# A change to a kernel

A Trainium2 kernel in raw Bass. Each change is traced through the code before it is run; then its result is given, and at the end why.

## The inputs

The reference program's inputs, by name, type and shape:

~~~text
x: float32 [128, 64, 256]
adj: int32 [128, 64, 64]
L0_gnn_W_proj: float32 [256, 256]
L0_gnn_W_att: float32 [8, 64]
L0_gnn_b_att: float32 [8]
L1_gnn_attn_w: float32 [3, 512]
L1_gnn_attn_b: float32 [3]
L1_gnn_W1: float32 [3, 256, 1024]
L1_gnn_b1: float32 [3, 1024]
L1_gnn_W2: float32 [3, 1024, 256]
L1_gnn_b2: float32 [3, 256]
L1_gnn_g1: float32 [3, 256]
L1_gnn_beta1: float32 [3, 256]
L1_gnn_g2: float32 [3, 256]
L1_gnn_beta2: float32 [3, 256]
~~~

## The kernel

This version passes the check below. Parts that the changes do not touch are left out, as marked.

~~~python
from contextlib import ExitStack
import concourse.bass as bass
from concourse import mybir
F32 = mybir.dt.float32
F32R = mybir.dt.float32r
I32 = mybir.dt.int32
ALU = mybir.AluOpType
ACT = mybir.ActivationFunctionType
AX = mybir.AxisListType.X
P = 128
NEG = -1e30
SLOPE = 0.2
EPS = 1e-5
def at_least(eng, sem, value):
    if not isinstance(value, int) or value > 0:
        eng.wait_ge(sem, value)
def pause(eng, sem, value, own):
    if not isinstance(value, int) or value > 0:
        eng.wait_ge(sem, value)
        eng.sem_inc(own, 1)
class Steps:
    def __init__(self, eng, sem, per):
        self.eng, self.sem, self.per, self.base, self.k = eng, sem, per, 0, 0
    def unit(self, n):
        assert self.k in (0, self.per), self.k
        self.base, self.k = n * self.per, 0
    def done(self, instruction):
        self.k += 1
        instruction.then_inc(self.sem, 1)
    def wait(self):
        self.eng.wait_ge(self.sem, self.base + self.k)
def graph_net(nc, x, adj, w_proj, w_att, b_att, attn_w, attn_b, w1, b1, w2, b2, g1, beta1, g2, beta2, out):
    B, N, D = x.shape
    H, K2 = w_att.shape
    HK = K2 // 2
    L, _, F = w1.shape
    NT = B * N // P
    GPT = P // N
    KD = D // P
    CF = F // P
    TG = 4
    NG = NT // TG
    TOK = TG * P
    QG = 4
    LAPS = NG // QG
    SLOTS = L * QG
    WC = D + 2 * H
    HC = HK + 1
    RING = 2
# ... lines 50 to 52 left out
    res_d = nc.dram_tensor("first_block_out", (P, NT, D), F32, kind="Internal").ap()
    act_d = nc.dram_tensor("second_block_in", (P, NT, D), F32, kind="Internal").ap()
    def row(ap, n):
        return ap.rearrange("(a n) -> a n", a=1).broadcast_to([P, n])
    ctx = ExitStack()
    with ctx:
        def sb(name, shape, dt=F32, where=None):
            return (where or ctx).enter_context(nc.sbuf_tensor(name, shape, dt))
        def sem(name):
            return ctx.enter_context(nc.semaphore(name))
        bank = [ctx.enter_context(nc.psum_tensor(f"bank{i}", [P, 512], F32)) for i in range(8)]
        ident = sb("ident", [P, P])
        node_of = sb("node_of", [P, N])
        same_graph = sb("same_graph", [P, P])
        minus_half = sb("minus_half", [P, TG])
# ... lines 68 to 77 left out
        with setup:
# ... lines 79 to 91 left out
            JOBS = [(l, which) for l in range(L) for which in (1, 2)]
            blk = setup.enter_context(nc.Block())
            @blk.sync
            def _(sp):
                with nc.allow_non_contiguous_dma(reason="small columns"):
                    for k in range(KD):
                        sp.dma_start(wcat[:, k, 0:D], w_proj[k * P:(k + 1) * P, :]).then_inc(s_cat, 16)
                    for i in range(2):
                        sp.dma_start(watt_row[:, i], w_att[:, i * HK:(i + 1) * HK].rearrange("(a h) k -> a h k", a=1)
                                     .broadcast_to([P, H, HK])).then_inc(s_cat, 16)
                    sp.dma_start(b1_raw[:], b1.rearrange("l (c p) -> p l c", p=P)).then_inc(s_col, 16)
                    sp.dma_start(g1_col[:], g1.rearrange("l (c p) -> p l c", p=P)).then_inc(s_col, 16)
                    sp.dma_start(beta1_col[:], beta1.rearrange("l (c p) -> p l c", p=P)).then_inc(s_col, 16)
                    for n, (l, which) in enumerate(JOBS):
                        if n >= 2:
                            sp.wait_ge(s_lo, n - 1 + 1)
                        if which == 1:
                            sp.dma_start(stage[:, n % 2, :].rearrange("p (c f) -> p c f", c=KD),
                                         w1[l].rearrange("(c p) f -> p c f", p=P)).then_inc(s_w[n % 2], 16)
                        else:
                            sp.dma_start(stage[:, n % 2, :].rearrange("p (c d) -> p c d", c=CF),
                                         w2[l].rearrange("(c p) d -> p c d", p=P)).then_inc(s_w[n % 2], 16)
            @blk.gpsimd
            def _(pool):
                pool.memset(ident[:], 0.0).then_inc(s_fill, 1)
                pool.memset(node_of[:], 0.0).then_inc(s_fill, 1)
                pool.memset(minus_half[:], -0.5).then_inc(s_const, 1)
                pool.wait_ge(s_fill, 2)
                pool.affine_select(out=ident[:], in_=ident[:], compare_op=ALU.not_equal, fill=1.0, base=0,
                                   pattern=[[-1, P]], channel_multiplier=1).then_inc(s_const, 1)
                pool.affine_select(out=node_of[:], in_=node_of[:], compare_op=ALU.not_equal, fill=1.0, base=0,
                                   pattern=[[-1, N]], channel_multiplier=1).then_inc(s_fill, 1)
                pool.wait_ge(s_fill, 3)
                pool.affine_select(out=node_of[:], in_=node_of[:], compare_op=ALU.not_equal, fill=1.0, base=-N,
                                   pattern=[[-1, N]], channel_multiplier=1).then_inc(s_const, 1)
                with nc.allow_non_contiguous_dma(reason="broadcast rows"):
                    for l in range(L):
                        for dst, src in ((g1_row, g1), (c1_row, beta1), (g2_row, g2), (beta2_row, beta2), (b2_row, b2)):
                            pool.dma_start(dst[:, l, :], row(src[l], D)).then_inc(s_rows, 16)
                        pool.dma_start(att_row[:, l].rearrange("p a d -> p (a d)"), row(attn_w[l], 2 * D)).then_inc(s_rows, 16)
                    pool.dma_start(attb_row[:], row(attn_b, L)).then_inc(s_rows, 16)
                    pool.dma_start(batt_row[:], row(b_att, H)).then_inc(s_rows, 16)
                pool.wait_ge(s_rows, 16 * (6 * L + 2))
                pool.tensor_tensor(c1_row[:], c1_row[:], b2_row[:], ALU.add).then_inc(s_const, 1)
            @blk.tensor
            def _(pe):
                pe.wait_ge(s_col, 48)
                for l in range(L):
                    n = 2 * l
                    pe.wait_ge(s_w[0], 16 * (l + 1))
                    for c in range(CF):
                        for k in range(KD):
                            mm = pe.matmul(bank[0][:, l * CF + c:l * CF + c + 1],
                                           stage[:, n % 2, k * F + c * P:k * F + (c + 1) * P], beta1_col[:, l, k:k + 1],
                                           start=(k == 0), stop=(k == KD - 1))
                    mm.then_inc(s_bias, 1)
            @blk.scalar
            def _(act):
                act.wait_ge(s_su, 2 * KD * 2)
                act.copy(wcat_hi[:], wcat[:]).then_inc(s_hi, 1)
                for n, (l, which) in enumerate(JOBS):
                    if which == 1:
                        act.wait_ge(s_scaled, (l + 1) * KD)
                        act.copy(w1_hi[:, l].rearrange("p c f -> p (c f)"), stage[:, n % 2, :]).then_inc(s_hi, 1)
                    else:
                        act.wait_ge(s_w[1], 16 * (l + 1))
                        act.copy(w2_hi[:, l].rearrange("p c f -> p (c f)"), stage[:, n % 2, :]).then_inc(s_hi, 1)
            @blk.vector
            def _(dve):
                dve.memset(same_graph[:], 0.0).then_inc(s_same, 1)
                dve.wait_ge(s_same, 1)
                for g in range(GPT):
                    dve.memset(same_graph[g * N:(g + 1) * N, g * N:(g + 1) * N], 1.0).then_inc(s_same, 1)
                dve.wait_ge(s_cat, 16 * (KD + 2))
                done = 0
                for k in range(KD):
                    for i in range(2):
                        if done:
                            dve.wait_ge(s_su, done)
                        dve.tensor_tensor(prod[:], wcat[:, k, 0:D].rearrange("p (h k) -> p h k", h=H), watt_row[:, i],
                                          ALU.mult).then_inc(s_su, 1)
                        dve.wait_ge(s_su, done + 1)
                        dve.tensor_reduce(wcat[:, k, D + i * H:D + (i + 1) * H], prod[:], AX, ALU.add).then_inc(s_su, 1)
                        done += 2
                dve.wait_ge(s_hi, 1)
                dve.tensor_tensor(wcat_lo[:], wcat[:], wcat_hi[:].bitcast(F32), ALU.subtract).then_inc(s_lo, 1)
                dve.wait_ge(s_col, 48)
                for n, (l, which) in enumerate(JOBS):
                    if which == 1:
                        dve.wait_ge(s_bias, l + 1)
                        dve.tensor_tensor(b1_col[:, l], bank[0][:, l * CF:(l + 1) * CF], b1_raw[:, l], ALU.add).then_inc(s_b1, 1)
                        for k in range(KD):
                            w = stage[:, n % 2, k * F:(k + 1) * F]
                            dve.tensor_scalar(w, w, g1_col[:, l, k:k + 1], None, ALU.mult).then_inc(s_scaled, 1)
                        dve.wait_ge(s_scaled, (l + 1) * KD)
                        hi, lo = w1_hi, w1_lo
                    else:
                        hi, lo = w2_hi, w2_lo
                    dve.wait_ge(s_hi, n + 2)
                    dve.tensor_tensor(lo[:, l].rearrange("p c f -> p (c f)"), stage[:, n % 2, :],
                                      hi[:, l].rearrange("p c f -> p (c f)").bitcast(F32), ALU.subtract).then_inc(s_lo, 1)
                dve.wait_ge(s_lo, len(JOBS) + 1)
        first = ExitStack()
        with first:
            XR = 16
            xin = sb("xin", [P, XR, D], where=first)
            adjin = sb("adjin", [P, XR, N], I32, where=first)
            hrelu = sb("hrelu", [P, 2, D], where=first)
            hT_hi, hT_lo = (sb(n, [P, 2, D], F32R, where=first) for n in ("hT_hi", "hT_lo"))
            xh = sb("xh", [P, 4, H, HC], where=first)
            a_src = sb("a_src", [P, 2, H], where=first)
            a_dst = sb("a_dst", [P, 2, H], where=first)
            dst_diag = sb("dst_diag", [P, H, N], where=first)
            no_edge = sb("no_edge", [P, N], where=first)
            masked, scored, leaky, shifted = (sb(n, [P, H, N], where=first) for n in ("masked", "scored", "leaky", "shifted"))
            top, top_s, top_l = (sb(n, [P, H], where=first) for n in ("top", "top_s", "top_l"))
# ... lines 208 to 211 left out
            x_res = sb("x_res", [P, 8, D], where=first)
            x_act = sb("x_act", [P, 8, D], where=first)
            stats = sb("stats", [P, 2, 6], where=first)
            mv = sb("mv", [P, 4, 2], where=first)
            rstd = sb("rstd", [P, 4, 1], where=first)
            nmr = sb("nmr", [P, 4, 1], where=first)
            mv2, rstd2, nmr2 = (sb(n, [P, 4, k], where=first) for n, k in (("mv2", 2), ("rstd2", 1), ("nmr2", 1)))
            vare, vare2 = (sb(n, [P, 4, 1], where=first) for n in ("vare", "vare2"))
# ... lines 220 to 229 left out
            HEAD, LAG = 12, 7
            def steps(eng, step):
                for tau in range(HEAD):
                    step(tau, tau)
                with eng.Fori(HEAD // 4, NT // 4) as i:
                    for t in range(4):
                        step(i * 4 + t, t)
                for tau in range(NT, NT + LAG):
                    step(tau, tau)
            def has(T):
                return not isinstance(T, int) or 0 <= T < NT
            @blk.sync
            def _(sp):
                def load_group(g, part):
                    pause(sp, q_ld, 32 * g, q_own_sp)
                    sp.dma_start(xin[:, part * 4:part * 4 + 4, :], x_v[:, bass.ts(g, 4), :]).then_inc(q_ld, 16)
                    sp.dma_start(adjin[:, part * 4:part * 4 + 4, :], adj_v[:, bass.ts(g, 4), :]).then_inc(q_ld, 16)
                def store_group(g, half):
                    pause(sp, q_res, 4 * g + 4, q_own_sp)
                    pause(sp, q_act, 4 * g + 4, q_own_sp)
                    pause(sp, q_st, 32 * g, q_own_sp)
                    sp.dma_start(res_d[:, bass.ts(g, 4), :], x_res[:, half * 4:half * 4 + 4, :]).then_inc(q_st, 16)
                    sp.dma_start(act_d[:, bass.ts(g, 4), :], x_act[:, half * 4:half * 4 + 4, :]).then_inc(q_st, 16)
                for g in range(4):
                    load_group(g, g)
                with sp.Fori(0, NG // 4 - 1) as i:
                    for part in range(4):
                        store_group(i * 4 + part, part % 2)
                        load_group(i * 4 + (part + 4), part)
                for g in range(NG - 4, NG):
                    store_group(g, g % 2)
                sp.wait_ge(q_st, 32 * NG)
            @blk.tensor
            def _(pe):
                def step(tau, t):
                    T, r = tau - 6, (t - 6)
                    if has(T):
                        pe.wait_ge(q_ev, 2 * T + 2)
                        pe.wait_ge(q_xh, T + 1)
                        at_least(pe, q_res, T)
                        for h in range(H):
                            mm = pe.matmul(bank[7][:, h * HC:(h + 1) * HC], weights_T[:, r % 2, h, :],
                                           xh[:, r % 4, h, :], start=True, stop=True)
                        mm.then_inc(q_ag, 1)
                    T, r = tau - 5, (t - 5)
                    if has(T):
                        pe.wait_ge(q_e, 2 * T + 2)
                        at_least(pe, q_ev, 2 * T)
                        for h in range(H):
                            mm = pe.transpose(bank[5 + h // 4][:, (h % 4) * P:(h % 4 + 1) * P], weights[:, h, :], ident[:])
                        mm.then_inc(q_wt, 1)
                    T, r = tau - 4, (t - 4)
                    if has(T):
                        pe.wait_ge(q_diag, T + 1)
                        at_least(pe, q_msk, T)
                        pe.matmul(bank[4][:], same_graph[:], dst_diag[:].rearrange("p h j -> p (h j)"),
                                  start=True, stop=True).then_inc(q_bc, 1)
                    T, r = tau - 3, (t - 3)
                    if has(T):
                        pe.wait_ge(q_lo, T + 1)
                        at_least(pe, q_xh, T - 1)
                        at_least(pe, q_asd, 2 * (T - 1))
                        for k in range(KD):
                            for p, (a, w) in enumerate(((hT_hi, wcat_hi), (hT_hi, wcat_lo), (hT_lo, wcat_hi))):
                                mm = pe.matmul(bank[2 + r % 2][:, 0:WC], a[:, r % 2, k * P:(k + 1) * P], w[:, k, :],
                                               start=(k == 0 and p == 0), stop=(k == KD - 1 and p == 2))
                        mm.then_inc(q_xp, 1)
                    T, r = tau - 2, (t - 2)
                    if has(T):
                        pe.wait_ge(q_h, T + 1)
                        at_least(pe, q_lo, T - 1)
                        for k in range(KD):
                            mm = pe.transpose(bank[r % 2][:, k * P:(k + 1) * P], hrelu[:, r % 2, k * P:(k + 1) * P], ident[:])
                        mm.then_inc(q_tr, 1)
                steps(pe, step)
            @blk.scalar
            def _(act):
                def step(tau, t):
                    T, r = tau - 7, (t - 7)
                    if has(T):
                        act.wait_ge(q_nmr2, T + 1)
                        if r % 4 == 0:
                            at_least(act, q_st, 8 * (T - 4))
                        act.activation(x_act[:, T % 8, :],
                                       x_res[:, T % 8, :], ACT.Relu,
                                       bias=nmr2[:, r % 4, :], scale=rstd2[:, r % 4, :]).then_inc(q_act, 1)
                    T, r = tau - 5, (t - 5)
                    if has(T):
                        act.wait_ge(q_wt, T + 1)
                        at_least(act, q_ag, T - 1)
                        for b in range(2):
                            act.copy(weights_T[:, r % 2, 4 * b:4 * b + 4, :].rearrange("p h i -> p (h i)"),
                                     bank[5 + b][:]).then_inc(q_ev, 1)
                    T, r = tau - 4, (t - 4)
                    if has(T):
                        act.wait_ge(q_d, T + 1)
                        at_least(act, q_wt, T)
                        if isinstance(T, int) and T == 0:
                            act.wait_ge(q_zero, 1)
                        for g in range(GPT):
                            act.activation(weights[g * N:(g + 1) * N, :, g * N:(g + 1) * N],
                                           shifted[g * N:(g + 1) * N], ACT.Exp).then_inc(q_e, 1)
                    T, r = tau - 3, (t - 3)
                    if has(T):
                        act.wait_ge(q_xp, T + 1)
                        at_least(act, q_ag, T - 3)
                        if isinstance(T, int) and T == 0:
                            act.wait_ge(q_zero, 2)
                        act.copy(xh[:, r % 4, :, 0:HK], bank[2 + r % 2][:, 0:D].rearrange("p (h k) -> p h k", h=H)).then_inc(q_xh, 1)
                    T, r = tau - 2, (t - 2)
                    if has(T):
                        act.wait_ge(q_tr, T + 1)
                        at_least(act, q_xp, T - 1)
                        act.copy(hT_hi[:, r % 2, :], bank[r % 2][:, 0:D]).then_inc(q_hi, 1)
                    T, r = tau - 1, (t - 1)
                    if has(T):
                        act.wait_ge(q_nmr, T + 1)
                        at_least(act, q_tr, T - 1)
                        act.activation(hrelu[:, r % 2, :], xin[:, T % XR, :], ACT.Relu,
                                       bias=nmr[:, r % 4, :], scale=rstd[:, r % 4, :]).then_inc(q_h, 1)
                steps(act, step)
            @blk.gpsimd
            def _(pool):
                def step(tau, t):
                    T, r = tau - 6, (t - 6)
                    if has(T):
                        pool.wait_ge(q_mv2, 2 * T + 2)
                        pool.tensor_tensor(rstd2[:, r % 4, :], vare2[:, r % 4, :], minus_half[:, 0:1], ALU.pow).then_inc(q_rs2, 1)
                    T, r = tau - 4, (t - 4)
                    if has(T):
                        pool.wait_ge(q_msk, T + 1)
                        at_least(pool, q_d, T)
                        pool.tensor_tensor(scored[:], masked[:], a_src[:, r % 2, :].unsqueeze(2).broadcast_to([P, H, N]),
                                           ALU.add).then_inc(q_sc, 1)
                    T, r = tau - 3, (t - 3)
                    if has(T):
                        pool.wait_ge(q_asd, 2 * T + 2)
                        at_least(pool, q_bc, T)
                        pool.tensor_tensor(dst_diag[:], node_of[:].unsqueeze(1).broadcast_to([P, H, N]),
                                           a_dst[:, r % 2, :].unsqueeze(2).broadcast_to([P, H, N]), ALU.mult).then_inc(q_diag, 1)
                    T, r = tau, t
                    if has(T):
                        pool.wait_ge(q_mv, 2 * T + 2)
                        pool.tensor_tensor(rstd[:, r % 4, :], vare[:, r % 4, :], minus_half[:, 0:1], ALU.pow).then_inc(q_rs, 1)
                steps(pool, step)
            @blk.vector
            def _(dve):
                dve.memset(weights[:], 0.0).then_inc(q_zero, 1)
                dve.memset(xh[:, :, :, HK:HC], 1.0).then_inc(q_zero, 1)
                score = Steps(dve, q_vs, 5)
                heads = Steps(dve, q_vh, 3)
                def step(tau, t):
                    T, r = tau - 7, (t - 7)
                    if has(T):
                        dve.wait_ge(q_rs2, T + 1)
                        dve.scalar_tensor_tensor(nmr2[:, r % 4, :], mv2[:, r % 4, 0:1], -1.0, rstd2[:, r % 4, :],
                                                 ALU.mult, ALU.mult).then_inc(q_nmr2, 1)
                    T, r = tau - 6, (t - 6)
                    if has(T):
                        heads.unit(T)
                        dve.wait_ge(q_ag, T + 1)
                        G = bank[7][:, 0:H * HC].rearrange("p (h k) -> p h k", h=H)
                        heads.done(dve.reciprocal(inv[:].unsqueeze(2), G[:, :, HK:HC]))
                        heads.wait()
                        heads.done(dve.scalar_tensor_tensor(headout[:].rearrange("p (h k) -> p h k", h=H), G[:, :, 0:HK],
                                                            0.0, inv[:].unsqueeze(2).broadcast_to([P, H, HK]),
                                                            ALU.max, ALU.mult))
                        heads.wait()
                        if r % 4 == 0:
                            at_least(dve, q_st, 8 * (T - 4))
                        xr = x_res[:, T % 8, :]
                        dve.tensor_tensor(xr, headout[:], xin[:, T % XR, :], ALU.add).then_inc(q_res, 1)
                        pause(dve, q_res, T + 1, q_own)
                        heads.done(dve.bn_stats(stats[:, 1, :], xr))
                        heads.wait()
                        dve.sem_inc(q_own, 1)
                        dve.bn_aggr(mv2[:, r % 4, :], stats[:, 1, :]).then_inc(q_mv2, 1)
                        dve.wait_ge(q_mv2, 2 * T + 1)
                        dve.tensor_scalar(vare2[:, r % 4, :], mv2[:, r % 4, 1:2], EPS, None, ALU.add).then_inc(q_mv2, 1)
                    T, r = tau - 4, (t - 4)
                    if has(T):
                        score.unit(T)
                        score.done(dve.tensor_scalar(no_edge[:], adjin[:, T % XR, :], 0.0, NEG, ALU.is_le, ALU.mult))
                        score.wait()
                        dve.wait_ge(q_bc, T + 1)
                        at_least(dve, q_sc, T)
                        dve.tensor_tensor(masked[:], bank[4][:].rearrange("p (h j) -> p h j", h=H),
                                          no_edge[:].unsqueeze(1).broadcast_to([P, H, N]), ALU.add).then_inc(q_msk, 1)
                        dve.wait_ge(q_msk, T + 1)
                        score.done(dve.tensor_reduce(top[:], masked[:], AX, ALU.max))
                        score.wait()
                        score.done(dve.tensor_tensor(top_s[:], top[:], a_src[:, r % 2, :], ALU.add))
                        score.wait()
                        score.done(dve.scalar_tensor_tensor(top_l[:], top_s[:], SLOPE, top_s[:], ALU.mult, ALU.max))
                        dve.wait_ge(q_sc, T + 1)
                        score.done(dve.scalar_tensor_tensor(leaky[:], scored[:], SLOPE, scored[:], ALU.mult, ALU.max))
                        score.wait()
                        at_least(dve, q_e, 2 * T)
                        dve.tensor_tensor(shifted[:], leaky[:], top_l[:].unsqueeze(2).broadcast_to([P, H, N]),
                                          ALU.subtract).then_inc(q_d, 1)
                    T, r = tau - 3, (t - 3)
                    if has(T):
                        dve.wait_ge(q_xh, T + 1)
                        at_least(dve, q_sc, T - 1)
                        at_least(dve, q_diag, T - 1)
                        X = bank[2 + r % 2]
                        dve.tensor_tensor(a_src[:, r % 2, :], X[:, D:D + H], batt_row[:], ALU.add).then_inc(q_asd, 1)
                        dve.tensor_copy(a_dst[:, r % 2, :], X[:, D + H:D + 2 * H]).then_inc(q_asd, 1)
                    T, r = tau - 2, (t - 2)
                    if has(T):
                        dve.wait_ge(q_hi, T + 1)
                        at_least(dve, q_xp, T - 1)
                        dve.tensor_tensor(hT_lo[:, r % 2, :], bank[r % 2][:, 0:D], hT_hi[:, r % 2, :].bitcast(F32),
                                          ALU.subtract).then_inc(q_lo, 1)
                    T, r = tau - 1, (t - 1)
                    if has(T):
                        dve.wait_ge(q_rs, T + 1)
                        dve.scalar_tensor_tensor(nmr[:, r % 4, :], mv[:, r % 4, 0:1], -1.0, rstd[:, r % 4, :],
                                                 ALU.mult, ALU.mult).then_inc(q_nmr, 1)
                    T, r = tau, t
                    if has(T):
                        if t % 4 == 0:
                            pause(dve, q_ld, 32 * (T // 4 + 1), q_own)
                        dve.bn_stats(stats[:, 0, :], xin[:, T % XR, :]).then_inc(q_s, 1)
                        pause(dve, q_s, T + 1, q_own)
                        dve.bn_aggr(mv[:, r % 4, :], stats[:, 0, :]).then_inc(q_mv, 1)
                        dve.wait_ge(q_mv, 2 * T + 1)
                        dve.tensor_scalar(vare[:, r % 4, :], mv[:, r % 4, 1:2], EPS, None, ALU.add).then_inc(q_mv, 1)
                steps(dve, step)
        projection.close()
        second = ExitStack()
        with second:
# ... lines 462 to 486 left out
            HID, FF = (bank[0], bank[1]), (bank[2], bank[3])
            SPREAD, ATT_T = bank[4], bank[5]
            AGG = NT_B = (bank[6], bank[7])
# ... lines 490 to 504 left out
            def laps(eng, before, lap):
                before()
                with eng.Fori(0, LAPS - 1) as i:
                    lap(i, False)
                lap(LAPS - 1, True)
            def layer_group(s):
                return s % SLOTS // QG, s % QG
            @blk.sync
            def _(sp):
                def load(lap, g):
                    n = lap * QG + g
                    sp.dma_start(x_cur[:, g], act_d[:, bass.ts(n, TG), :]).then_inc(s_in[g], 16)
                    sp.dma_start(adj_raw[:, g], adj_v[:, bass.ts(n, TG), :]).then_inc(s_in[g], 16)
                def load_res(lap, g):
                    n = lap * QG + g
                    sp.dma_start(x_fin[:, g % 2], res_d[:, bass.ts(n, TG), :]).then_inc(s_res[g % 2], 16)
                def before():
                    for g in range(QG):
                        load(0, g)
                    for g in range(2):
                        load_res(0, g)
                def refill(i, g, last):
                    if not last:
                        pause(sp, s_u, TG * (i * SLOTS + (L - 1) * QG + g + 1), s_own_sp)
                        load(i + 1, g)
                def put_out(i, g, last):
                    n = i * QG + g
                    pause(sp, s_fin, n + 3, s_own_sp)
                    sp.dma_start(out_v[:, bass.ts(n, TG), :], x_fin[:, g % 2]).then_inc(s_out[g % 2], 16)
                    pause(sp, s_out[g % 2], 16 * (i * (QG // 2) + g // 2 + 1), s_own_sp)
                    if g < 2:
                        load_res(i, g + 2)
                    elif not last:
                        load_res(i + 1, g - 2)
                def lap(i, last):
                    for g in range(3):
                        refill(i, g, last)
                    put_out(i, 0, last)
                    refill(i, 3, last)
                    for g in range(1, QG):
                        put_out(i, g, last)
                laps(sp, before, lap)
            @blk.tensor
            def _(pe):
                pe.sem_inc(s_ff, RING)
                def spread(V, s):
                    pe.wait_ge(s_dg, V + 1)
                    pe.matmul(SPREAD[:, 0:TG * N], same_graph[:], diag2[:].rearrange("p t j -> p (t j)"),
                              start=True, stop=True).then_inc(s_spread, 1)
                def turn_attn(V, s):
                    pe.wait_ge(s_at, GPT * (V + 1))
                    for t in range(TG):
                        mm = pe.transpose(ATT_T[:, t * P:(t + 1) * P], attn[:, t, :], ident[:])
                    mm.then_inc(s_atT, 1)
                def aggregate(V, s):
                    l, g = layer_group(s)
                    pe.wait_ge(s_atk, V + 1)
                    for t in range(TG):
                        mm = pe.matmul(AGG[t // 2][:, (t % 2) * D:(t % 2 + 1) * D], attn_T[:, t, :], x_cur[:, g, t, :],
                                       start=True, stop=True)
                    mm.then_inc(s_agg, 1)
                def turn_n(V, s):
                    for k in range(KD):
                        if k == 0:
                            pe.wait_ge(s_n, TG * (V + 1))
                        for t in range(TG):
                            mm = pe.transpose(NT_B[k][:, t * P:(t + 1) * P], n_tok[:, t, k * P:(k + 1) * P], ident[:])
                        mm.then_inc(s_nT, 1)
# ... lines 573 to 593 left out
                def before():
                    spread(0, 0)
                    turn_attn(0, 0)
                    aggregate(0, 0)
                    spread(1, 1)
                    turn_n(0, 0)
                def lap(i, last):
                    for s in range(SLOTS):
                        U = i * SLOTS + s
# ... lines 603 to 619 left out
            def _(act):
                act.sem_inc(s_gelu, 2)
                def gelu(U, s, c):
                    l, g = layer_group(s)
                    act.wait_ge(s_hid, CF * U + c + 1)
                    act.wait_ge(s_ff, CF * U + c + 1)
                    act.activation(hid[:, c % RING, :], HID[c % 2][:], ACT.Gelu, bias=b1_col[:, l, c:c + 1])
                    act.activation(hid_hi[:, c % RING, :], HID[c % 2][:], ACT.Gelu, bias=b1_col[:, l, c:c + 1]).then_inc(s_gelu, 1)
                def norm_y(U, par, ts):
                    for t in ts:
                        act.wait_ge(s_nmf, U + 1)
                        act.activation(y_tok[:, par, t, :], y_tok[:, par, t, :], ACT.Identity, bias=nm_f[:, t:t + 1],
                                       scale=rs_f[:, t:t + 1]).then_inc(s_yn, 1)
                def exp(V, s):
                    act.wait_ge(s_sh, V + 1)
                    at_least(act, s_atT, V)
                    for g in range(GPT):
                        act.activation(attn[g * N:(g + 1) * N, :, g * N:(g + 1) * N],
                                       shifted2[g * N:(g + 1) * N], ACT.Exp).then_inc(s_at, 1)
                def keep_attn(V, s):
                    act.wait_ge(s_atT, V + 1)
                    at_least(act, s_agg, V)
                    act.copy(attn_T[:].rearrange("p t i -> p (t i)"), ATT_T[:]).then_inc(s_atk, 1)
                def norm_n(V, s):
                    act.wait_ge(s_nma, V + 1)
                    for t in range(TG):
                        act.activation(n_tok[:, t, :], n_tok[:, t, :], ACT.Identity, bias=nm_a[:, t:t + 1],
                                       scale=rs_a[:, t:t + 1]).then_inc(s_n, 1)
                def split_n(V, s):
                    for k in range(KD):
                        act.wait_ge(s_nT, KD * V + k + 1)
                        act.copy(nT_hi[:, s % 2, k, :], NT_B[k][:]).then_inc(s_nhi, 1)
                def before():
                    act.wait_ge(s_zero, 1)
                    exp(0, 0)
                    keep_attn(0, 0)
                    norm_n(0, 0)
                    split_n(0, 0)
                    exp(1, 1)
                def lap(i, last):
                    for s in range(SLOTS):
                        U = i * SLOTS + s
                        nxt, nxt2 = not last or s + 1 < SLOTS, not last or s + 2 < SLOTS
                        for c in range(CF):
                            gelu(U, s, c)
                            if nxt and c == 0:
                                keep_attn(U + 1, s + 1)
                            if s > 0 and c in (2, 3):
                                norm_y(U - 1, (s - 1) % 2, range(2 * c - 4, 2 * c - 2))
                            if nxt and c == 6:
                                norm_n(U + 1, s + 1)
                            if nxt and c == CF - 1:
                                split_n(U + 1, s + 1)
                        if nxt2:
                            exp(U + 2, s + 2)
                    norm_y(i * SLOTS + SLOTS - 1, 1, range(TG))
                laps(act, before, lap)
            @blk.gpsimd
            def _(pool):
                pool.sem_inc(s_fin, 2)
                pool.sem_inc(s_x, 4)
                def rstd_of(dst, src, wait, count, done):
                    pool.wait_ge(wait, count)
                    pool.tensor_tensor(dst[:], src[:], minus_half[:], ALU.pow).then_inc(done, 1)
                def post(i, s, nxt):
                    l, g = layer_group(s)
                    U = i * SLOTS + s
                    pool.wait_ge(s_yn, TG * (U + 1))
                    y = y_tok[:, s % 2]
                    xg = x_cur[:, g] if l < L - 1 else y
                    pool.tensor_tensor(xg, y, g2_row[:, l].unsqueeze(1).broadcast_to([P, TG, D]), ALU.mult).then_inc(s_x, 1)
                    if nxt:
                        rstd_n(U + 2)
                    pool.wait_ge(s_x, 2 * U + 5)
                    pool.tensor_tensor(xg, xg, beta2_row[:, l].unsqueeze(1).broadcast_to([P, TG, D]), ALU.add).then_inc(s_x, 1)
                    if l == L - 1:
                        pool.wait_ge(s_x, 2 * U + 6)
                        pool.wait_ge(s_res[g % 2], 16 * (i * (QG // 2) + g // 2 + 1))
                        pool.tensor_tensor(x_fin[:, g % 2], x_fin[:, g % 2], y, ALU.add).then_inc(s_fin, 1)
                def make_base(V, s):
                    l, g = layer_group(s)
                    pool.wait_ge(s_n, TG * (V + 1))
                    pool.tensor_tensor(base[:, s % 2], n_tok[:], g1_row[:, l].unsqueeze(1).broadcast_to([P, TG, D]),
                                       ALU.mult).then_inc(s_base, 1)
                    pool.wait_ge(s_base, 2 * V + 1)
                    pool.tensor_tensor(base[:, s % 2], base[:, s % 2], c1_row[:, l].unsqueeze(1).broadcast_to([P, TG, D]),
                                       ALU.add).then_inc(s_base, 1)
                def rstd_n(V):
                    rstd_of(rs_a, ve_a, s_mva, (TG + 1) * (V + 1), s_rsa)
                def rstd_y(U):
                    rstd_of(rs_f, ve_f, s_mvf, (TG + 1) * (U + 1), s_rsf)
                def before():
                    rstd_n(0)
                    make_base(0, 0)
                def lap(i, last):
                    for s in range(SLOTS):
                        U, nxt = i * SLOTS + s, not last or s + 1 < SLOTS
                        if s > 0:
                            rstd_y(U - 1)
                            post(i, s - 1, nxt)
                        elif nxt:
                            rstd_n(U + 1)
                        if nxt:
                            make_base(U + 1, s + 1)
                    rstd_y(i * SLOTS + SLOTS - 1)
                    post(i, SLOTS - 1, False)
                laps(pool, before, lap)
            @blk.vector
            def _(dve):
# ... lines 729 to 731 left out
                def split(U, c):
                    dve.wait_ge(s_gelu, CF * U + c + 3)
                    dve.tensor_tensor(hid_lo[:, c % RING, :], hid[:, c % RING, :], hid_hi[:, c % RING, :].bitcast(F32),
                                      ALU.subtract).then_inc(s_split, 1)
                def take_y(i, s):
                    U = i * SLOTS + s
# ... lines 738 to 747 left out
                def stats_y(U, s):
                    for t in range(TG):
                        dve.wait_ge(s_y, TG * (U + 1) + t + 1)
                        dve.bn_stats(st_f[:, t, :], y_tok[:, s % 2, t, :]).then_inc(s_stf, 1)
                    pause(dve, s_stf, TG * U + TG, s_own)
                    for t in range(TG):
                        dve.bn_aggr(mv_f[:, t, :], st_f[:, t, :]).then_inc(s_mvf, 1)
                    dve.wait_ge(s_mvf, (TG + 1) * U + TG)
                    dve.tensor_scalar(ve_f[:].unsqueeze(2), mv_f[:, :, 1:2], EPS, None, ALU.add).then_inc(s_mvf, 1)
                def shift_y(U, s):
                    dve.wait_ge(s_rsf, U + 1)
                    dve.scalar_tensor_tensor(nm_f[:].unsqueeze(2), mv_f[:, :, 0:1], -1.0, rs_f[:].unsqueeze(2),
                                             ALU.mult, ALU.mult).then_inc(s_nmf, 1)
                def dots_of(i, s, ts):
                    l, g = layer_group(s)
                    V = i * SLOTS + s
# ... lines 764 to 774 left out
                def diagonal(i, s):
                    l, g = layer_group(s)
                    V = i * SLOTS + s
# ... lines 778 to 792 left out
                def scores(i, s):
                    l, g = layer_group(s)
                    V = i * SLOTS + s
# ... lines 796 to 814 left out
                def sums(V):
                    dve.wait_ge(s_at, GPT * (V + 1))
                    dve.tensor_reduce(row_sum[:], attn[:], AX, ALU.add).then_inc(s_inv, 1)
                    dve.wait_ge(s_inv, 2 * V + 1)
                    dve.reciprocal(row_inv[:], row_sum[:]).then_inc(s_inv, 1)
                def residual(i, s):
                    l, g = layer_group(s)
                    V = i * SLOTS + s
# ... lines 823 to 829 left out
                def stats_n(V):
                    for t in range(TG):
                        dve.wait_ge(s_u, TG * V + t + 1)
                        dve.bn_stats(st_a[:, t, :], n_tok[:, t, :]).then_inc(s_sta, 1)
                    pause(dve, s_sta, TG * V + TG, s_own)
                    for t in range(TG):
                        dve.bn_aggr(mv_a[:, t, :], st_a[:, t, :]).then_inc(s_mva, 1)
                    dve.wait_ge(s_mva, (TG + 1) * V + TG)
                    dve.tensor_scalar(ve_a[:].unsqueeze(2), mv_a[:, :, 1:2], EPS, None, ALU.add).then_inc(s_mva, 1)
                def shift_n(V):
                    dve.wait_ge(s_rsa, V + 1)
                    dve.scalar_tensor_tensor(nm_a[:].unsqueeze(2), mv_a[:, :, 0:1], -1.0, rs_a[:].unsqueeze(2),
                                             ALU.mult, ALU.mult).then_inc(s_nma, 1)
                def split_n(V, s):
                    for k in range(KD):
                        dve.wait_ge(s_nhi, KD * V + k + 1)
                        dve.tensor_tensor(nT_lo[:, s % 2, k, :], NT_B[k][:], nT_hi[:, s % 2, k, :].bitcast(F32),
                                          ALU.subtract).then_inc(s_nlo, 1)
                def before():
                    for V in range(2):
                        dots_of(0, V, range(TG))
                        diagonal(0, V)
                        scores(0, V)
                        if V == 0:
                            sums(0)
                            residual(0, 0)
                            stats_n(0)
                            shift_n(0)
                    split_n(0, 0)
                def lap(i, last):
                    for s in range(SLOTS):
                        U = i * SLOTS + s
# ... lines 862 to 896 left out
_INS = ['x', 'adj', 'L0_gnn_W_proj', 'L0_gnn_W_att', 'L0_gnn_b_att', 'L1_gnn_attn_w', 'L1_gnn_attn_b', 'L1_gnn_W1',
        'L1_gnn_b1', 'L1_gnn_W2', 'L1_gnn_b2', 'L1_gnn_g1', 'L1_gnn_beta1', 'L1_gnn_g2', 'L1_gnn_beta2']
_OUTS = [((128, 64, 256), 'float32')]
def kernel(**inputs):
# ... lines 901 to 906 left out
    for name in _INS:
        a = _np.ascontiguousarray(inputs[name])
        arrays[f"in_{name}_dram"] = a
        args.append(nc.dram_tensor(f"in_{name}_dram", a.shape, _mybir.dt.from_np(a.dtype), kind="ExternalInput").ap())
    for i, (shape, dtype) in enumerate(_OUTS):
        dt = _mybir.dt.from_np(_np.dtype(dtype))
        args.append(nc.dram_tensor(f"out_{i}_dram", shape, dt, kind="ExternalOutput").ap())
# ... lines 914 to 918 left out
~~~

## The check

Each version is built for the chip and then run in the instruction-level simulator with its race detector on. The run must end, and the outputs must be finite and agree with the reference within bounds. A version can fail by a data race, a semaphore race, a deadlock, NaN or inf, wrong values, a read of memory that it has not written, or a refusal by the build. The simulator fills memory that was never written with NaN and refuses most reads of bytes that still belong to an earlier tile.

## Change 1, to the kernel above

~~~diff
--- before.py
+++ after.py
@@ -262,6 +262,12 @@
             @blk.tensor
             def _(pe):
                 def step(tau, t):
+                    T, r = tau - 4, (t - 4)
+                    if has(T):
+                        pe.wait_ge(q_diag, T + 1)
+                        at_least(pe, q_msk, T)
+                        pe.matmul(bank[4][:], same_graph[:], dst_diag[:].rearrange("p h j -> p (h j)"),
+                                  start=True, stop=True).then_inc(q_bc, 1)
                     T, r = tau - 6, (t - 6)
                     if has(T):
                         pe.wait_ge(q_ev, 2 * T + 2)
@@ -278,12 +284,6 @@
                         for h in range(H):
                             mm = pe.transpose(bank[5 + h // 4][:, (h % 4) * P:(h % 4 + 1) * P], weights[:, h, :], ident[:])
                         mm.then_inc(q_wt, 1)
-                    T, r = tau - 4, (t - 4)
-                    if has(T):
-                        pe.wait_ge(q_diag, T + 1)
-                        at_least(pe, q_msk, T)
-                        pe.matmul(bank[4][:], same_graph[:], dst_diag[:].rearrange("p h j -> p (h j)"),
-                                  start=True, stop=True).then_inc(q_bc, 1)
                     T, r = tau - 3, (t - 3)
                     if has(T):
                         pe.wait_ge(q_lo, T + 1)
@@ -305,14 +305,6 @@
             @blk.scalar
             def _(act):
                 def step(tau, t):
-                    T, r = tau - 7, (t - 7)
-                    if has(T):
-                        act.wait_ge(q_nmr2, T + 1)
-                        if r % 4 == 0:
-                            at_least(act, q_st, 8 * (T - 4))
-                        act.activation(x_act[:, T % 8, :],
-                                       x_res[:, T % 8, :], ACT.Relu,
-                                       bias=nmr2[:, r % 4, :], scale=rstd2[:, r % 4, :]).then_inc(q_act, 1)
                     T, r = tau - 5, (t - 5)
                     if has(T):
                         act.wait_ge(q_wt, T + 1)
@@ -320,6 +312,24 @@
                         for b in range(2):
                             act.copy(weights_T[:, r % 2, 4 * b:4 * b + 4, :].rearrange("p h i -> p (h i)"),
                                      bank[5 + b][:]).then_inc(q_ev, 1)
+                    T, r = tau - 2, (t - 2)
+                    if has(T):
+                        act.wait_ge(q_tr, T + 1)
+                        at_least(act, q_xp, T - 1)
+                        act.copy(hT_hi[:, r % 2, :], bank[r % 2][:, 0:D]).then_inc(q_hi, 1)
+                    T, r = tau - 3, (t - 3)
+                    if has(T):
+                        act.wait_ge(q_xp, T + 1)
+                        at_least(act, q_ag, T - 3)
+                        if isinstance(T, int) and T == 0:
+                            act.wait_ge(q_zero, 2)
+                        act.copy(xh[:, r % 4, :, 0:HK], bank[2 + r % 2][:, 0:D].rearrange("p (h k) -> p h k", h=H)).then_inc(q_xh, 1)
+                    T, r = tau - 1, (t - 1)
+                    if has(T):
+                        act.wait_ge(q_nmr, T + 1)
+                        at_least(act, q_tr, T - 1)
+                        act.activation(hrelu[:, r % 2, :], xin[:, T % XR, :], ACT.Relu,
+                                       bias=nmr[:, r % 4, :], scale=rstd[:, r % 4, :]).then_inc(q_h, 1)
                     T, r = tau - 4, (t - 4)
                     if has(T):
                         act.wait_ge(q_d, T + 1)
@@ -329,24 +339,14 @@
                         for g in range(GPT):
                             act.activation(weights[g * N:(g + 1) * N, :, g * N:(g + 1) * N],
                                            shifted[g * N:(g + 1) * N], ACT.Exp).then_inc(q_e, 1)
-                    T, r = tau - 3, (t - 3)
-                    if has(T):
-                        act.wait_ge(q_xp, T + 1)
-                        at_least(act, q_ag, T - 3)
-                        if isinstance(T, int) and T == 0:
-                            act.wait_ge(q_zero, 2)
-                        act.copy(xh[:, r % 4, :, 0:HK], bank[2 + r % 2][:, 0:D].rearrange("p (h k) -> p h k", h=H)).then_inc(q_xh, 1)
-                    T, r = tau - 2, (t - 2)
-                    if has(T):
-                        act.wait_ge(q_tr, T + 1)
-                        at_least(act, q_xp, T - 1)
-                        act.copy(hT_hi[:, r % 2, :], bank[r % 2][:, 0:D]).then_inc(q_hi, 1)
-                    T, r = tau - 1, (t - 1)
-                    if has(T):
-                        act.wait_ge(q_nmr, T + 1)
-                        at_least(act, q_tr, T - 1)
-                        act.activation(hrelu[:, r % 2, :], xin[:, T % XR, :], ACT.Relu,
-                                       bias=nmr[:, r % 4, :], scale=rstd[:, r % 4, :]).then_inc(q_h, 1)
+                    T, r = tau - 7, (t - 7)
+                    if has(T):
+                        act.wait_ge(q_nmr2, T + 1)
+                        if r % 4 == 0:
+                            at_least(act, q_st, 8 * (T - 4))
+                        act.activation(x_act[:, T % 8, :],
+                                       x_res[:, T % 8, :], ACT.Relu,
+                                       bias=nmr2[:, r % 4, :], scale=rstd2[:, r % 4, :]).then_inc(q_act, 1)
                 steps(act, step)
             @blk.gpsimd
             def _(pool):
@@ -378,7 +378,45 @@
                 dve.memset(xh[:, :, :, HK:HC], 1.0).then_inc(q_zero, 1)
                 score = Steps(dve, q_vs, 5)
                 heads = Steps(dve, q_vh, 3)
+                def statistics(tau, t):
+                    T, r = tau - 1, (t - 1)
+                    if has(T):
+                        dve.wait_ge(q_rs, T + 1)
+                        dve.scalar_tensor_tensor(nmr[:, r % 4, :], mv[:, r % 4, 0:1], -1.0, rstd[:, r % 4, :],
+                                                 ALU.mult, ALU.mult).then_inc(q_nmr, 1)
+                    T, r = tau, t
+                    if has(T):
+                        if t % 4 == 0:
+                            pause(dve, q_ld, 32 * (T // 4 + 1), q_own)
+                        dve.bn_stats(stats[:, 0, :], xin[:, T % XR, :]).then_inc(q_s, 1)
+                        pause(dve, q_s, T + 1, q_own)
+                        dve.bn_aggr(mv[:, r % 4, :], stats[:, 0, :]).then_inc(q_mv, 1)
+                        dve.wait_ge(q_mv, 2 * T + 1)
+                        dve.tensor_scalar(vare[:, r % 4, :], mv[:, r % 4, 1:2], EPS, None, ALU.add).then_inc(q_mv, 1)
                 def step(tau, t):
+                    T, r = tau - 4, (t - 4)
+                    if has(T):
+                        score.unit(T)
+                        score.done(dve.tensor_scalar(no_edge[:], adjin[:, T % XR, :], 0.0, NEG, ALU.is_le, ALU.mult))
+                        score.wait()
+                        dve.wait_ge(q_bc, T + 1)
+                        at_least(dve, q_sc, T)
+                        dve.tensor_tensor(masked[:], bank[4][:].rearrange("p (h j) -> p h j", h=H),
+                                          no_edge[:].unsqueeze(1).broadcast_to([P, H, N]), ALU.add).then_inc(q_msk, 1)
+                        dve.wait_ge(q_msk, T + 1)
+                        score.done(dve.tensor_reduce(top[:], masked[:], AX, ALU.max))
+                    statistics(tau, t)
+                    if has(T):
+                        score.wait()
+                        score.done(dve.tensor_tensor(top_s[:], top[:], a_src[:, r % 2, :], ALU.add))
+                        score.wait()
+                        score.done(dve.scalar_tensor_tensor(top_l[:], top_s[:], SLOPE, top_s[:], ALU.mult, ALU.max))
+                        dve.wait_ge(q_sc, T + 1)
+                        score.done(dve.scalar_tensor_tensor(leaky[:], scored[:], SLOPE, scored[:], ALU.mult, ALU.max))
+                        score.wait()
+                        at_least(dve, q_e, 2 * T)
+                        dve.tensor_tensor(shifted[:], leaky[:], top_l[:].unsqueeze(2).broadcast_to([P, H, N]),
+                                          ALU.subtract).then_inc(q_d, 1)
                     T, r = tau - 7, (t - 7)
                     if has(T):
                         dve.wait_ge(q_rs2, T + 1)
@@ -406,27 +444,6 @@
                         dve.bn_aggr(mv2[:, r % 4, :], stats[:, 1, :]).then_inc(q_mv2, 1)
                         dve.wait_ge(q_mv2, 2 * T + 1)
                         dve.tensor_scalar(vare2[:, r % 4, :], mv2[:, r % 4, 1:2], EPS, None, ALU.add).then_inc(q_mv2, 1)
-                    T, r = tau - 4, (t - 4)
-                    if has(T):
-                        score.unit(T)
-                        score.done(dve.tensor_scalar(no_edge[:], adjin[:, T % XR, :], 0.0, NEG, ALU.is_le, ALU.mult))
-                        score.wait()
-                        dve.wait_ge(q_bc, T + 1)
-                        at_least(dve, q_sc, T)
-                        dve.tensor_tensor(masked[:], bank[4][:].rearrange("p (h j) -> p h j", h=H),
-                                          no_edge[:].unsqueeze(1).broadcast_to([P, H, N]), ALU.add).then_inc(q_msk, 1)
-                        dve.wait_ge(q_msk, T + 1)
-                        score.done(dve.tensor_reduce(top[:], masked[:], AX, ALU.max))
-                        score.wait()
-                        score.done(dve.tensor_tensor(top_s[:], top[:], a_src[:, r % 2, :], ALU.add))
-                        score.wait()
-                        score.done(dve.scalar_tensor_tensor(top_l[:], top_s[:], SLOPE, top_s[:], ALU.mult, ALU.max))
-                        dve.wait_ge(q_sc, T + 1)
-                        score.done(dve.scalar_tensor_tensor(leaky[:], scored[:], SLOPE, scored[:], ALU.mult, ALU.max))
-                        score.wait()
-                        at_least(dve, q_e, 2 * T)
-                        dve.tensor_tensor(shifted[:], leaky[:], top_l[:].unsqueeze(2).broadcast_to([P, H, N]),
-                                          ALU.subtract).then_inc(q_d, 1)
                     T, r = tau - 3, (t - 3)
                     if has(T):
                         dve.wait_ge(q_xh, T + 1)
@@ -441,20 +458,6 @@
                         at_least(dve, q_xp, T - 1)
                         dve.tensor_tensor(hT_lo[:, r % 2, :], bank[r % 2][:, 0:D], hT_hi[:, r % 2, :].bitcast(F32),
                                           ALU.subtract).then_inc(q_lo, 1)
-                    T, r = tau - 1, (t - 1)
-                    if has(T):
-                        dve.wait_ge(q_rs, T + 1)
-                        dve.scalar_tensor_tensor(nmr[:, r % 4, :], mv[:, r % 4, 0:1], -1.0, rstd[:, r % 4, :],
-                                                 ALU.mult, ALU.mult).then_inc(q_nmr, 1)
-                    T, r = tau, t
-                    if has(T):
-                        if t % 4 == 0:
-                            pause(dve, q_ld, 32 * (T // 4 + 1), q_own)
-                        dve.bn_stats(stats[:, 0, :], xin[:, T % XR, :]).then_inc(q_s, 1)
-                        pause(dve, q_s, T + 1, q_own)
-                        dve.bn_aggr(mv[:, r % 4, :], stats[:, 0, :]).then_inc(q_mv, 1)
-                        dve.wait_ge(q_mv, 2 * T + 1)
-                        dve.tensor_scalar(vare[:, r % 4, :], mv[:, r % 4, 1:2], EPS, None, ALU.add).then_inc(q_mv, 1)
                 steps(dve, step)
         projection.close()
         second = ExitStack()
~~~

### Trace

1. Hunks in order.
   - PE: the T = tau-4 matmul (bank[4], same_graph, dst_diag, q_diag, q_msk, q_bc) moves to the head of the step.
   - ACT: the tau-7 Relu (x_act, q_nmr2, q_st, q_act) leaves the head.
   - ACT: the tau-2 copy (hT_hi, banks 0/1), tau-3 copy (xh, banks 2/3) and tau-1 Relu (hrelu) now follow tau-5, in that order. Exp (weights, q_e) and then tau-7 come last.
   - DVE: nmr and the tau statistics become `statistics`.
   - DVE: the tau-4 score block goes first, with `statistics(tau, t)` after the reduce into top. Then come 7, 6, 3, 2.
   - Pool: not altered, order 6, 4, 3, 0.

2. Does `statistics` disturb T and r of the second half of the score block? It is a nested function with its own locals, so the second `if has(T):` still sees tau-4. The Steps counter score counts no_edge, top, top_s, top_l, leaky, which is 5 as `per` says; statistics adds nothing to q_vs. Closed.

3. PE hoist. At tau the matmul needs q_diag >= tau-3, from Pool's T = tau-4 product in Pool step tau-1. That needs q_asd from DVE block 3 of step tau-1. It also needs q_msk >= tau-4, whose last increment is DVE's step tau-1. Everything comes from an earlier step, so the hoist makes no loop. The bank[4] overwrite still waits for masked through `at_least(pe, q_msk, T)`.

4. ACT reorder. Copy tau-2 needs q_tr >= tau-1, from PE's last block of step tau. That block needs q_h >= tau-1 (ACT step tau-1) and q_lo >= tau-3. PE blocks before it need q_e for tau-5 and q_ev for tau-6, both from ACT step tau-1; PE block 6 also needs q_res >= tau-6, from DVE step tau-1. Copy tau-3 needs q_xp >= tau-2, from PE step tau, where q_lo >= tau-2 comes from DVE step tau-1. Relu tau-1 needs q_nmr >= tau, from `statistics` of the same step, before any wait on ACT's exp. No loop from these moves.

5. Buffers before tau = 6.
   - a_src slot (tau-3)%2 is rewritten after `at_least(dve, q_sc, T - 1)`, and DVE's own top_s reader was awaited by score.wait.
   - no_edge is rewritten after the previous masked completed (`dve.wait_ge(q_msk, T + 1)`).
   - stats[:, 0] is rewritten after the `q_mv, 2 * T + 1` wait, and shifted waits q_e.
   - hT_hi waits q_xp, while hT_lo reads the bank only after q_hi.

   No unordered pair appears in these.

6. DVE against the unaltered Pool. The second half of the score block has `dve.wait_ge(q_sc, T + 1)` with T = tau-4. q_sc rises only in Pool's block 4, after Pool's block 6: `pool.wait_ge(q_mv2, 2 * T + 2)` with T = tau-6. q_mv2 rises only in DVE block 6, at bn_aggr into mv2 and the tensor_scalar into vare2. In the old DVE order block 6 preceded the score block; now it follows it. Can Pool still reach its add in time?

7. By hand.
   - tau = 4: Pool has no block 6 (T = -2), adds T = 0, q_sc = 1. DVE needs q_sc >= 1 and proceeds.
   - tau = 5: Pool's block 6 has T = -1 and is skipped; q_msk = 2 leads to q_sc = 2; DVE needs 2 and proceeds.
   - tau = 6: Pool's block 6 has T = 0 and waits for q_mv2 >= 2. DVE in its step 6 does masked for T = 2 (q_msk = 3), statistics, top_s, top_l, then waits for q_sc >= 3. q_sc is 2, since the add for T = 2 stands behind Pool's wait. q_mv2 is 0, since heads for T = 0 stand behind DVE's wait.

   Each engine runs its own instruction stream, so neither wait can be passed over.

8. Could another increment free it? Among the printed blocks q_sc is incremented only by the scored add, and q_mv2 only by the two instructions of DVE block 6. HEAD is 12, so tau = 6 is in the unrolled prologue with plain integers; both waits are emitted. No timing avoids it.

9. Does statistics of step 6 stop before that? It needs q_rs >= 6, from Pool step 5 (T = 5). Pool step 5 needs q_asd >= 6 (DVE step 5), q_bc >= 2 and q_mv >= 12; all are met. So DVE does arrive at the wait.

10. Weighing: ACT and PE moves hold, and the buffer guards traced hold up to tau = 6. The DVE/Pool loop on q_sc and q_mv2 is met on every schedule at tau = 6, before any output. The unseen lines do not bear on it. The forecast is a hang in the first block.

Verdict before the run: it deadlocks (chance of passing: 2 in 100).

### Result

The version deadlocked.

~~~text
DeadlockException: Deadlock detected!
simulate(): machine quiescent with 7 timeline(s) still parked — deadlock:
  Core 0: PL waits for DVE, DVE waits for PL.
  The program has branches, so an instruction said to be still to come may never run.
  Core 0: PL is stuck at I-1519 (TensorTensor, kernel.py:357): q_mean_var2 (Sem142) is 0 and must be >= 2. DVE I-1858 (BNStatsAggregate, kernel.py:444) would add 1, but comes 9 instructions after I-1843, where DVE is stuck; 31 more instructions would add to it.
  Core 0: DVE is stuck at I-1843 (TensorScalarPtr, kernel.py:415): q_scored (Sem135) is 2 and must be >= 3. PL I-1522 (TensorTensor, kernel.py:362) would add 1, but comes 2 instructions after I-1519, where PL is stuck; 13 more instructions would add to it.
  Core 0: SP is stuck at I-275 (EventSemaphore): q_res (Sem141) is 0 and must be >= 4. DVE I-1852 (TensorTensor, kernel.py:439) would add 1, but comes 5 instructions after I-1843, where DVE is stuck; 15 more instructions would add to it.
  Core 0: PE is stuck at I-545 (EventSemaphore, just before kernel.py:269): q_diag (Sem132) is 3 and must be >= 4. PL I-1525 (TensorTensor, kernel.py:368) would add 1, but comes 4 instructions after I-1519, where PL is stuck; 12 more instructions would add to it.
  Core 0: ACT is stuck at I-1142 (EventSemaphore, just before kernel.py:340): q_shifted (Sem136) is 2 and must be >= 3. DVE I-1846 (TensorTensor, kernel.py:418) would add 1, but comes 2 instructions after I-1843, where DVE is stuck; 13 more instructions would add to it.
~~~

## Trying a fix

Steps 6 and 7 found it: Pool, at 2 of `q_mv2`, holds back the add that would raise `q_sc` from 2 to 3, while DVE's wait for that 3 holds back `bn_aggr`. SP, PE and ACT merely follow. Pool's add must precede its `rstd2` block.

~~~diff
--- before.py
+++ after.py
@@ -352,8 +352,4 @@
             def _(pool):
                 def step(tau, t):
-                    T, r = tau - 6, (t - 6)
-                    if has(T):
-                        pool.wait_ge(q_mv2, 2 * T + 2)
-                        pool.tensor_tensor(rstd2[:, r % 4, :], vare2[:, r % 4, :], minus_half[:, 0:1], ALU.pow).then_inc(q_rs2, 1)
                     T, r = tau - 4, (t - 4)
                     if has(T):
@@ -362,4 +358,8 @@
                         pool.tensor_tensor(scored[:], masked[:], a_src[:, r % 2, :].unsqueeze(2).broadcast_to([P, H, N]),
                                            ALU.add).then_inc(q_sc, 1)
+                    T, r = tau - 6, (t - 6)
+                    if has(T):
+                        pool.wait_ge(q_mv2, 2 * T + 2)
+                        pool.tensor_tensor(rstd2[:, r % 4, :], vare2[:, r % 4, :], minus_half[:, 0:1], ALU.pow).then_inc(q_rs2, 1)
                     T, r = tau - 3, (t - 3)
                     if has(T):
~~~

Pool's add then needs only `q_msk` from DVE's first half and `q_d` from the step before, so DVE passes to block 6 and releases `rstd2`. DVE needs `q_rs2`, `q_rs` and `q_diag` only from earlier Pool steps, so no new loop appears. The remaining risk is a race hidden by the hang: ACT's late Relu against reuse of `nmr2` and `rstd2`, or `top_l` against `shifted`. Four slots and in-order chains make that unlikely. Chance of passing: 88 in 100.

The patched version passed the check.

The run confirms that the pair is gone and that nothing it hid fails the check; the patched version was not run on a chip. The patch cures the fault and gives up nothing of the change: `rstd2` now follows Pool's add, but DVE already raises `q_mv2` only after that add. The cause's "Pool, at 2 of `q_mv2`" must be read as Pool waiting for a count of 2: the count stands at 0.

## Why change 1 failed

The deciding rule is in the code and the message: each stream waits in program order, so two engines lock when each waits for an increment that the other has placed behind its own wait. Before the change DVE ran heads before scores, which matched Pool's order and protected these lines. The Trainium skill's PSUM page calls the VectorE and GpSimdE queues strict FIFO, so a chip would hang too.

The trace in hindsight. The forecast was right, and steps 6 and 7 decided it. The values in step 9 also recount: `q_rs` 6, `q_asd` 6, `q_bc` 2, `q_mv` 12, so DVE does reach the wait.

The first result settles step 8's claim that no other increment frees the pair in that run. Steps 3 and 4 cleared the PE and ACT moves; the patched version keeps those moves and passes, which agrees with them.

To carry over. When blocks of a software-pipelined step are reordered on one engine, list the order of the same blocks on each engine it exchanges semaphores with, and walk each step at which another block first becomes live: here, at tau = 6, DVE's wait on `q_sc` preceded the increments that Pool needed before its add.
